# A change to a kernel

A Trainium2 kernel in raw Bass. Each change is traced through the code before it is run; then its result is given, and at the end why.

## The inputs

From the reference program:

~~~python
kernel_name = 'mk_prb_d1_jaxref_r8_9037d1'
_drawn_inputs = setup_inputs
def setup_inputs(seed: int=0):
    np.random.seed(seed)
    _w = jnp.asarray
    def _L0_attn_setup():
        import jax, jax.numpy as jnp
        import numpy as np
        EMBED_DIM = 128
        NUM_HEADS = 16
        HEAD_DIM = EMBED_DIM // NUM_HEADS
        BATCH = 2
        SEQ = 256
        NEG_INF = float('-inf')
        key = jax.random.key(seed)
        k1, k2, k3, k4, k5 = jax.random.split(key, 5)
        return {'query': jax.random.normal(k1, (BATCH, SEQ, EMBED_DIM), dtype=jnp.float32), 'key': jax.random.normal(k2, (BATCH, SEQ, EMBED_DIM), dtype=jnp.float32), 'value': jax.random.normal(k3, (BATCH, SEQ, EMBED_DIM), dtype=jnp.float32), 'in_proj_weight': jax.random.normal(k4, (3 * EMBED_DIM, EMBED_DIM), dtype=jnp.float32) * (1.0 / np.sqrt(EMBED_DIM)), 'out_proj_weight': jax.random.normal(k5, (EMBED_DIM, EMBED_DIM), dtype=jnp.float32) * (1.0 / np.sqrt(EMBED_DIM))}
    _L0_attn_in = _L0_attn_setup()
    def _L0_ffn_setup():
        import jax, jax.numpy as jnp
        import numpy as np
        H, I, E_ROUTED, TOP_K = (128, 352, 7, 2)
        B, S = (4, 256)
        def _expert(h, g, u, d):
            return jnp.einsum('...i,hi->...h', jax.nn.silu(h @ g.T) * (h @ u.T), d)
        key = jax.random.key(seed)
        ks = jax.random.split(key, 10)
        sc = 0.02
        return {'x': jax.random.normal(ks[0], (B, S, H), dtype=jnp.float32), 'sg': jax.random.normal(ks[1], (I, H), dtype=jnp.float32) * sc, 'su': jax.random.normal(ks[2], (I, H), dtype=jnp.float32) * sc, 'sd': jax.random.normal(ks[3], (H, I), dtype=jnp.float32) * sc, 'rg': jax.random.normal(ks[4], (E_ROUTED, I, H), dtype=jnp.float32) * sc, 'ru': jax.random.normal(ks[5], (E_ROUTED, I, H), dtype=jnp.float32) * sc, 'rd': jax.random.normal(ks[6], (E_ROUTED, H, I), dtype=jnp.float32) * sc, 'wr': jax.random.normal(ks[7], (E_ROUTED, H), dtype=jnp.float32) * sc, 'rb': jnp.zeros((E_ROUTED,), dtype=jnp.float32)}
    _L0_ffn_in = _L0_ffn_setup()
    _d = {'L0_attn_query': _L0_attn_in['query'], 'L0_attn_key': _L0_attn_in['key'], 'L0_attn_value': _L0_attn_in['value'], 'L0_attn_in_proj_weight': _L0_attn_in['in_proj_weight'], 'L0_attn_out_proj_weight': _L0_attn_in['out_proj_weight'], 'L0_ffn_sg': _L0_ffn_in['sg'], 'L0_ffn_su': _L0_ffn_in['su'], 'L0_ffn_sd': _L0_ffn_in['sd'], 'L0_ffn_rg': _L0_ffn_in['rg'], 'L0_ffn_ru': _L0_ffn_in['ru'], 'L0_ffn_rd': _L0_ffn_in['rd'], 'L0_ffn_wr': _L0_ffn_in['wr'], 'L0_ffn_rb': _L0_ffn_in['rb']}
    _x0 = _d['L0_attn_query']
    _d['L0_attn_query'] = jax.random.normal(jax.random.fold_in(jax.random.key(seed), 1), (16, 256, 128), dtype=_x0.dtype)
    del _x0
    return _d
def setup_inputs(seed=0):
    import zlib
    import numpy as np
    out = dict(_drawn_inputs(seed))
    spreads = {'L0_ffn_rb': (0.0, 0.8)}
    factors = {'L0_ffn_sg': 5.812,
     'L0_ffn_su': 5.644,
     'L0_ffn_sd': 5.678,
     'L0_ffn_rg': 8.0,
     'L0_ffn_ru': 8.0,
     'L0_ffn_rd': 8.0,
     'L0_ffn_wr': 8.0}
    for name, (base, spread) in spreads.items():
        noise = np.random.default_rng([zlib.crc32(name.encode()), seed]).standard_normal(out[name].shape)
        drawn = base * np.exp(spread * noise) if base else spread * noise
        out[name] = jnp.asarray(drawn.astype(out[name].dtype))
    for name, factor in factors.items():
        out[name] = (out[name] * factor).astype(out[name].dtype)
    return out
~~~

## The kernel

This version passes the check below. Parts that the changes do not touch are left out, as marked.

~~~python
from contextlib import ExitStack
import numpy as np
import concourse.bass as bass
from concourse import mybir
F32 = mybir.dt.float32
F32R = mybir.dt.float32r
BF16 = mybir.dt.bfloat16
I32 = mybir.dt.int32
U32 = mybir.dt.uint32
ALU = mybir.AluOpType
ACT = mybir.ActivationFunctionType
AX = mybir.AxisListType
NB, SEQ, EMB = 16, 256, 128
HEADS, HD = 16, 8
QUADS = 4
NQ = NB * QUADS
TILES = NB * SEQ // 128
EXPERTS, INNER = 8, 352
ROUTED, TOPK = EXPERTS - 1, 2
TS = 512
HS = TS // 2
UNITS = (TOPK * NB * SEQ + ROUTED * (HS - 1)) // HS
NH = UNITS - (UNITS - ROUTED) // 2 * 2
NF = (UNITS - NH) // 2
NR = NF + NH
NSH = NB * SEQ // TS
NT = NR + NSH
SUB = TS // 128
MT = 3
LIST = UNITS * HS
WHOLE = [r for r in range(NR) if r % 3 != 2 and r != NR - 1]
HALVES = [r for r in range(NR) if r not in WHOLE]
assert len(WHOLE) == NF and len(HALVES) == NH > ROUTED
def subs(r):
    return SUB if r in WHOLE else SUB // 2
def start(r):
    return TS * WHOLE.index(r) if r in WHOLE else TS * NF + HS * HALVES.index(r)
def scattered(r, ring):
    return sum(16 * subs(k) for k in range(r % ring, r + 1, ring))
EARLY = 2
def routed(i):
    return i - EARLY if EARLY <= i < EARLY + NR else None
def shared(i):
    return None if routed(i) is not None else i if i < EARLY else i - NR
def place(c):
    return c if c < EARLY else c + NR
def columns(i):
    return TS if routed(i) is None else 128 * subs(routed(i))
def loaded(i):
    return 0 if i < EARLY else min(i - EARLY, NR) + 1
ADDS = {6: [(0, 0)], 7: [(0, 1)], 8: [(1, 0)], 9: [(1, 1)], 10: [(2, 0)], 11: [(2, 1)], 12: [(3, 0)],
        13: [(3, 1), (4, 0)], 14: [(4, 1)], 15: [(5, 0)], 16: [(5, 1), (6, 0)], 17: [(6, 1)], 18: [(7, 0)],
        19: [(7, 1)]}
def added(u):
    return ADDS.get(u - MT * (EARLY + NR), ())
def turning(i):
    return 1 if columns(i) == TS else 0
def finished(u):
    i, m = divmod(u, MT)
    if m == 2 and i - 1 in (EARLY + NR - 1, NT - 1):
        return i - 1
    if m == (1 - turning(i) if i < NT else 0) and i >= 2 and i - 2 not in (EARLY + NR - 1, NT - 1):
        return i - 2
    return None
def attention_parts(c):
    if c < 2:
        return None, 0
    if c < 4:
        return c - 2, MT * (place(c - 2) + 1)
    if c < 6:
        return None, MT * place(c - 4) + 1
    return c - 4, MT * (place(c - 4) + 1)
PARTS = {EARLY + r: EARLY + k for k, r in enumerate((12, 13, 15, 16))}
# ... lines 74 to 82 left out
def updated(c):
    return max(ADDED[c, k] for k in range(TOPK))
def before(c, n):
    return max([0] + [m for m in (RESULT[c], *(ADDED[c, k] for k in range(TOPK))) if m < n])
WB = 3 * 128
WC = MT * WB
TPX = EXPERTS * INNER // 128
WT = 3 * 128
N_PREP = 4
GROUP = 4
NG = TILES // GROUP
NK = 6
ROW = EMB + 2
NXG, NYS, NYG = 7, 4, 4
R_MAX = 24
NEG = -1e30
LEAST = -3e38
SCALE = float(HD) ** -0.5
EPS = 1e-5
C_ID, C_MASK, C_LT, C_ONE, C_THR, C_IDX, C_TRI = 0, 128, 256, 384, 388, 404, 404 + 2 * NR
C_ROW = C_TRI + ROUTED * ROUTED + 1
C_DEC = C_ROW + TILES
C_ALL = C_DEC + ROUTED
S_IN, S_V, S_R, S_OUT, S_ALL = 0, 256, 384, 392, 520
HEAD = 384
PAIRS = ((0, 1), (2, 3))
# ... lines 109 to 124 left out
def expert_loads(e):
    t, c = divmod((e + 1) % EXPERTS * INNER, 128)
    if c == 0:
        return t, [(t + 2, 0, 96)], (96, 128)
    parts = [(t, c, 128)]
    if c > 32:
        parts.append((t + 3, 0, c - 32))
    return t + 1, parts, (c - 32, c)
LOADED = [sum(16 * (1 + 2 * len(expert_loads(k)[1])) for k in range(e % 2, e + 1, 2)) for e in range(EXPERTS)]
def build(nc, x_d, small_d, rb_d, w_d, const_d, out_d):
    with ExitStack() as ctx:
        def sb(name, shape, dt=F32):
            return ctx.enter_context(nc.sbuf_tensor("sb_" + name, shape, dt))
        def sem(name):
            return ctx.enter_context(nc.semaphore(name))
# ... lines 140 to 153 left out
        wd = nc.dram_tensor("wd", (EXPERTS * 128, 2 * WC), F32).ap()
        xs_d = nc.dram_tensor("xs", (LIST, ROW), F32).ap()
        ys_d = nc.dram_tensor("ys", (TOPK * NB * SEQ, EMB), F32).ap()
        qk_d = nc.dram_tensor("qk", (4 * HEADS * 32, 512), F32).ap()
        work = sb("work", [128, 5120])
        ring = sb("ring", [128, 5120], F32R)
        P = [work[:, 1536 * k:1536 * k + 1536] for k in range(2)]
        v_sb = [work[:, 3072 + 1024 * k:4096 + 1024 * k].rearrange("p (s h c) -> p s h c", s=2, h=HEADS)
                for k in range(2)]
        qk4 = [ring[:, 512 * k:512 * k + 512] for k in range(NK)]
        q4 = [qk4[k][:, 0:256] for k in range(NK)]
        k4 = [qk4[k][:, 256:512] for k in range(NK)]
        q4b = [ring[:, 512 * NK + 256 * k:512 * NK + 256 * k + 256] for k in range(2)]
        mexp = [sb(f"mexp{k}", [128, 2, 128], F32R) for k in range(3)]
        blockmax = sb("blockmax", [128, 4, 4])
        qk_h = [sb("qk_h", [128, 512], F32R)[:, :], ring[:, 3584:4096]]
        qk_l = [sb("qk_l", [128, 512], F32R)[:, :], ring[:, 4096:4608]]
        qk_f = sb("qk_f", [128, 512])
        ot = sb("ot", [128, 256])
        on = [sb(f"on{k}", [128, 2, 128]) for k in range(2)]
        xo = [sb(f"xo{k}", [128, 2, 4, 4, HD + 1]) for k in range(2)]
        rden = sb("rden", [128, 32])
        mask_b = sb("mask_b", [128, 128], BF16)
        ident_b = sb("ident_b", [128, 128], BF16)
        lt_b = sb("lt_b", [128, 128], BF16)
        ones_b = sb("ones_b", [128, 128], BF16)
        stats = sb("stats", [128, TILES, 6])
        mv = sb("mv", [128, TILES, 2])
        rstd = sb("rstd", [128, TILES])
        std = sb("std", [128, TILES])
        eps = sb("eps", [128, 1])
        busy = sb("busy", [128, 512], BF16)
        warm = sb("warm", [128, 3])
        ones = o_all[:, 1024:1024 + SUB * ROW]
        stage = [o_all[:, 1552 + WC * k:1552 + WC * (k + 1)] for k in range(2)]
        blocks = [buf.rearrange("p (t m c) -> p t m c", t=MT, m=3) for buf in stage]
        rt_buf = sb("rt_buf", [128, 7, 8 * TILES])
        r_a, r_b, r_c, _, _, _, cum = [rt_buf[:, k, :].rearrange("p (e t) -> p e t", t=TILES) for k in range(7)]
        r_s = sb("r_s", [128, 6, TILES])
        chosen = [rt_buf[:, k, :].bitcast(BF16)[:, 0:ROUTED * TILES] for k in (3, 5)]
        r_e = sb("r_e", [128, 13, 8])
        wt = sb("wt", [128, TILES])
        posu = sb("posu", [128, TOPK, TILES], U32)
        etab = sb("etab", [128, NR], I32)
        wb = [sb(f"wb{k}", [128, 2 * WC], F32R) for k in range(3)]
        xn_flat = xn_all[:, :, :].rearrange("p t e -> p (t e)")
        xg = [xn_flat[:, SUB * ROW * k:SUB * ROW * (k + 1)].rearrange("p (j e) -> p j e", j=SUB) for k in range(NXG)]
        v_flat = v_all[:, :, :].rearrange("p t e -> p (t e)")
        yst = [v_flat[:, 512 * k:512 * k + 512] for k in range(NYS)]
        s_b = [v_flat[:, 2048 + 512 * k:2560 + 512 * k] for k in range(2)]
        hf = [v_flat[:, 3072 + 512 * k:3584 + 512 * k] for k in range(2)]
        ysb = [work[:, 4096 + 512 * k:4608 + 512 * k] for k in range(2)]
        yg = [[work[:, 1024 * a + 512 * k:1024 * a + 512 * k + 512].rearrange("p (j e) -> p j e", j=SUB)
               for k in range(TOPK)] for a in range(NYG)]
        fr = [ring[:, 512 * k:512 * k + 512] for k in range(10)]
        hh, hl = [qk_h[0], qk_l[0]], fr[4:6]
        xth, xtl = fr[1:3], [fr[3], fr[6]]
        def attention(c):
            k = attention_parts(c)[0]
            if k is None:
                return (fr[7], fr[9]) if c % 2 == 0 else (fr[8], fr[0])
            return xh_all[:, k * TS:(k + 1) * TS], xl_all[:, k * TS:(k + 1) * TS]
        ids = xn_all[:, :, EMB].bitcast(U32)
        gains = xn_all[:, :, EMB + 1]
        ps = ctx.enter_context(nc.psum_tensor("ps", [128, 8, 512], F32))
        S = [ps[:, h, 0:HEAD] for h in range(4)]
        T = [ps[:, 4 + h % 2, 0:HEAD] for h in range(4)]
        J, X = ps[:, 6, :], ps[:, 7, :]
        negm = ps[:, PAIRS[1][1], HEAD:HEAD + 8].rearrange("p (h t) -> p h t", t=2)
        TX = [ps[:, 4 + k, 0:256] for k in range(3)]
        VB = [ps[:, 4 + k, 0:272] for k in range(3)]
        G, U, Y = [ps[:, k, :] for k in (0, 1)], [ps[:, k, :] for k in (2, 3)], [ps[:, k, :] for k in (4, 5)]
        XT, YT = ps[:, 6, :], ps[:, 7, :]
        def ub(u):
            return Y[1] if u == 2 else U[u % 2]
        s_in = [sem(f"s_in{k}") for k in range(NG)]
        s_sml = sem("s_sml")
        s_cst = sem("s_cst")
        s_rb = sem("s_rb")
        s_zero = sem("s_zero")
        s_prep = sem("s_prep")
        s_std = sem("s_std")
        names = ("pq pk hq hk lq lk S max0 max1 mhi mx Mt q4b ST ex sel PV OT T xc rc nm busy "
                 "xn xp xT xh xl V va lg tT oT wcp wlo wzg wsp rs var0 var rt rx selb id0 id1 cnts cnt pos tabs "
                 "split stz pad kzero kone mexp0 ones1 onesb vz v1 "
                 "G U s mul hh hl dn Yc YT yo xgT xth xtl oh ol ob out")
        s = {n: sem("s_" + n) for n in names.split()}
        s_qk = [sem(f"s_qk{k}") for k in range(NK)]
        s_one = sem("s_one")
        s_qd = [sem(f"s_qd{k}") for k in range(2)]
        s_wld = [sem(f"s_wld{k}") for k in range(2)]
        s_wd = [sem(f"s_wd{k}") for k in range(3)]
        s_disp = [sem(f"s_disp{k}") for k in range(2 * TOPK)]
        s_wb = [[sem(f"s_wb{k}_{m}") for m in range(MT)] for k in range(3)]
        s_xg = [sem(f"s_xg{k}") for k in range(NXG)]
        s_ys = [sem(f"s_ys{k}") for k in range(NYS)]
        s_yg = [sem(f"s_yg{k}") for k in range(NYG)]
        x_v = x_d.rearrange("b (s p) e -> p (b s) e", p=128)
        w_v = w_d.rearrange("p (t m c) -> p t m c", t=TPX, m=3)
        out_v = out_d.rearrange("b (s p) e -> p (b s) e", p=128)
        N_COUNT = (7, 11)
        N_ROUTE = (0, 1, 2, 3, 5, 6, 7, 9, 10, 11, 13, 14, 15, 17, 18, 19, 21, 29, 33)
        N_SEND = 23
        N_ZERO = LIST // TS
        STEPS = range(-12, NQ + 3)
        FRONT = {0: range(-12, -8), 2: range(-8, -4), 5: [-4], 7: [-3], 9: [-2], 11: [-1]}
        SENDS = TOPK * TILES
        def sent(n):
            return max(0, min(n, NQ - 2) - N_SEND + 1) * SENDS // (NQ - 1 - N_SEND)
        def emptied(n):
            free = [m for m in range(20) if m % 4 != 2 and m % 3 != 2]
            return 0 if n < -1 else N_ZERO - len(free) + sum(m <= n for m in free)
        N_TURN = [next(n for n in STEPS if sent(n) >= k * TILES // 2) + 4 for k in (1, 2)]
        def quad(n):
            return n // 4, n % 4
        def stored(b):
            return 80 * (b // 2 + 1)
        def isq(n):
            return 0 <= n < NQ
        def isb(b):
            return 0 <= b < NB
        def side_out(n):
            return ps[:, n % 4, 256:512] if n < -4 else X[:, 256:512]
        block = ctx.enter_context(nc.Block())
        @block.sync
        def _(sp):
            for k in range(NG):
                part = slice(GROUP * k, GROUP * k + GROUP)
                sp.dma_start(x_sb[:, part, :], x_v[:, part, :]).then_inc(s_in[k], 16)
                if k == 0:
                    sp.dma_start(const[:, :], const_d).then_inc(s_cst, 16)
                    sp.dma_start(small[:, :], small_d).then_inc(s_sml, 16)
            sp.dma_start(rb[:, :], rb_d.partition_broadcast(128)).then_inc(s_rb, 16)
            def load_expert(e):
                if e >= 2:
                    sp.wait_ge(s["wsp"], e - 1)
                else:
                    sp.wait_ge(s["stz"], e + 1)
                whole, parts, _ = expert_loads(e)
                sp.dma_start(blocks[e % 2][:, 0:2, :, :], w_v[:, whole:whole + 2, :, :]).then_inc(s_wld[e % 2], 16)
                for t, a, z in parts:
                    sp.dma_start(blocks[e % 2][:, 2, 0:2, a:z], w_v[:, t, 0:2, a:z]).then_inc(s_wld[e % 2], 16)
                    sp.dma_start(blocks[e % 2][a:z, 2, 2, :], w_v[a:z, t, 2, :]).then_inc(s_wld[e % 2], 16)
            def store_expert(e):
                sp.wait_ge(s["wsp"], e + 1)
                sp.dma_start(wd[128 * e:128 * e + 128, :], wb[e % 3][:, :].bitcast(F32)).then_inc(s_wd[e % 3], 16)
            def heads_rows(b, r, a, z):
                rows = qk_d[b % 4 * 512:b % 4 * 512 + 512, a:z]
                return rows.rearrange("(g x) c -> g x c", x=32)[:, HD * r:HD * r + HD, :]
            sp.wait_ge(s["kzero"], 1)
            sp.wait_ge(s["kone"], 1)
            for b in range(4):
                sp.dma_start(heads_rows(b, 3, 0, 512), qk_f[:, :]).then_inc(s_one, 16)
            for n in STEPS:
                b, j = quad(n)
                if j == 2 and isb(b + 3):
                    sp.wait_ge(s["lq"], b + 4)
                    sp.wait_ge(s["lk"], b + 4)
                    if isb(b - 1):
                        sp.wait_ge(s["ST"], 8 * b)
                    hi, lo = qk_h[(b + 3) % 2], qk_l[(b + 3) % 2]
                    for r, q, k in ((0, hi, hi), (1, lo, hi), (2, hi, lo)):
                        for a, z, src in ((0, 512, q),) if q is k else ((0, 256, q), (256, 512, k)):
                            sp.dma_start(heads_rows(b + 3, r, a, z),
                                         src[:, a:z].bitcast(F32)).then_inc(s_qd[(b + 3) % 2], 16)
                if isq(n + NK):
                    m = n + NK
                    sp.wait_ge(s_qd[m // 4 % 2], stored(m // 4))
                    if isq(n):
                        sp.wait_ge(s["ST"], 2 * n + 2)
                    else:
                        sp.wait_ge(s_one, 64)
                    row = m // 4 % 4 * 512 + m % 4 * 128
                    sp.dma_start(qk4[m % NK].bitcast(F32), qk_d[row:row + 128, :]).then_inc(s_qk[m % NK], 16)
                if (n + 4) % 3 == 0 and 0 <= (n + 4) // 3 < EXPERTS:
                    load_expert((n + 4) // 3)
                if (n - 2) % 3 == 0 and 0 <= (n - 2) // 3 < EXPERTS:
                    store_expert((n - 2) // 3)
                if n == -1:
                    sp.wait_ge(s["ones1"], 1)
                for k in range(emptied(n - 1), emptied(n)):
                    rows = xs_d[TS * k:TS * (k + 1), :].rearrange("(p j) e -> p (j e)", j=SUB)
                    sp.dma_start(rows, ones).then_inc(s_zero, 16)
            def load_weights(w):
                if w > NR + 1:
                    return
                if 1 <= w <= NR:
                    e = sp.value_load(etab[0:1, w - 1:w], min_val=0, max_val=ROUTED - 1)
                    rows = bass.ds(e * 128, 128)
                else:
                    rows = slice(ROUTED * 128, EXPERTS * 128)
                for m in range(MT):
                    if w >= 3:
                        sp.wait_ge(s["dn"], MT * (w - 4 + EARLY) + m + 1)
                    cols = slice(2 * WB * m, 2 * WB * (m + 1))
                    sp.dma_start(wb[w % 3][:, cols].bitcast(F32), wd[rows, cols]).then_inc(s_wb[w % 3][m], 16)
            def load_tokens(i):
                if i >= NR:
                    return
                if i >= NXG:
                    k = i - NXG
                    sp.wait_ge(s_ys[k % NYS], scattered(k, NYS))
                rows = xs_d[start(i):start(i) + 128 * subs(i), :].rearrange("(p j) e -> p j e", j=subs(i))
                sp.dma_start(xg[i % NXG][:, 0:subs(i), :], rows).then_inc(s_xg[i % NXG], 16)
            def load_results(c):
                if c >= NSH:
                    return
                if c >= NYG:
                    sp.wait_ge(s["ob"], updated(c - NYG))
                for k in range(TOPK):
                    row = k * NB * SEQ + TS * c
                    sp.dma_start(yg[c % NYG][k], ys_d[row:row + TS, :].rearrange("(p j) e -> p j e", j=SUB))\
                        .then_inc(s_yg[c % NYG], 16)
            sp.wait_ge(s["tabs"], 1)
            for k in range(3):
                sp.wait_ge(s_wd[k], 16 * len(range(k, EXPERTS, 3)))
            for w in range(3):
                load_weights(w)
            for sent_part in s_disp:
                sp.wait_ge(sent_part, TILES // 2 * 16)
            sp.wait_ge(s["lg"], NB)
            for r in range(3):
                load_tokens(r)
            for r in range(NR):
                load_tokens(r + 3)
                load_weights(r + 3)
            for r in range(NR - NYS, NR):
                sp.wait_ge(s_ys[r % NYS], scattered(r, NYS))
            for c in range(NYG):
                load_results(c)
            for c in range(NSH):
                load_results(c + NYG)
                sp.wait_ge(s["ob"], max(RESULT[c], updated(c)))
                sp.dma_start(out_v[:, SUB * c:SUB * c + SUB, :], x_sb[:, SUB * c:SUB * c + SUB, :]).then_inc(s["out"], 16)
            sp.wait_ge(s["out"], NSH * 16)
        @block.gpsimd
        def _(pool):
            pool.memset(qk_f[:, 0:256], 0.0).then_inc(s["kzero"], 1)
            pool.wait_ge(s_cst, 16)
            pool.tensor_copy(qk_f[:, 256:512], const[:, C_ONE:C_ONE + 1].to_broadcast([128, 256])).then_inc(s["kone"], 1)
            for buf in mexp:
                pool.memset(buf[:, :, :].bitcast(F32), 0.0).then_inc(s["mexp0"], 1)
            pool.memset(ones, 1.0).then_inc(s["ones1"], 1)
            for f in range(5, NB, 2):
                pool.wait_ge(s["rs"], f // 2 + 1)
                for t in (2 * f, 2 * f + 1):
                    last = pool.tensor_scalar(xn_all[:, t, 0:EMB], x_sb[:, t, :], mv[:, t, 0:1], rstd[:, t:t + 1],
                                              ALU.subtract, ALU.mult)
                last.then_inc(s["xp"], 1)
            for k, buf in enumerate(v_sb):
                pool.memset(buf, 0.0).then_inc(s["vz"], 1)
                pool.wait_ge(s["vz"], k + 1)
                pool.memset(buf[:, :, :, HD:HD + 1], 1.0).then_inc(s["v1"], 1)
            pool.memset(ones_b[:, :], 1.0).then_inc(s["onesb"], 1)
            def split_block(e, k):
                part, high, low = WB * k, 2 * WB * k, 2 * WB * k + WB
                if k == 0:
                    pool.wait_ge(s_wld[e % 2], LOADED[e])
                    if e >= 3:
                        pool.wait_ge(s_wd[e % 3], 16 * (e // 3))
                pool.tensor_copy(wb[e % 3][:, high:high + WB], stage[e % 2][:, part:part + WB]).then_inc(s["wcp"], 1)
                pool.wait_ge(s["wcp"], MT * e + k + 1)
                for c in range(0, WB, 128):
                    a, h, z = part + c, high + c, low + c
                    last = pool.tensor_tensor(wb[e % 3][:, z:z + 128], stage[e % 2][:, a:a + 128],
                                              wb[e % 3][:, h:h + 128].bitcast(F32), ALU.subtract)
                last.then_inc(s["wlo"], 1)
                if k < MT - 1:
                    return
                pool.wait_ge(s["wlo"], MT * e + MT)
                _, _, (a, z) = expert_loads(min(e + 2, EXPERTS - 1))
                pool.memset(blocks[e % 2][:, 2, 0:2, a:z], 0.0).then_inc(s["wzg"], 1)
                pool.wait_ge(s["wzg"], e + 1)
                pool.memset(blocks[e % 2][a:z, 2, 2, :], 0.0).then_inc(s["wsp"], 1)
                pool.wait_ge(s["wsp"], e + 1)
            def send(k, t):
                pool.indirect_dma_start(out=xs_d, out_offset=bass.IndirectOffsetOnAxis(ap=posu[:, k, t:t + 1], axis=0),
                                        in_=xn_all[:, t, :], in_offset=None)\
                    .then_inc(s_disp[(TILES * k + t) // (TILES // 2)], 16)
            def sends(first, last):
                for m in range(first, last):
                    if m == 0:
                        pool.wait_ge(s["id0"], 1)
                        pool.wait_ge(s["pos"], 1)
                        pool.wait_ge(s_zero, N_ZERO * 16)
                    if m in (TILES, 3 * TILES // 2):
                        pool.wait_ge(s["id1"], m * 2 // TILES - 1)
                    send(m // TILES, m % TILES)
            for n in STEPS:
                b, j = quad(n)
                between = max(sent(n - 1), sent(n) - 1)
                if isq(n):
                    for k, pair in enumerate(PAIRS[::-1]):
                        if k:
                            sends(sent(n - 1), between)
                        pool.wait_ge(s["ex"], 2 * n + k + 1)
                        o = P[n % 2][:, HEAD * pair[0]:HEAD * pair[0] + 512].rearrange("p (k q) -> p k q", q=128)
                        pool.affine_select(out=o, in_=o, compare_op=ALU.is_ge, fill=0.0, base=0,
                                           pattern=[[0, 4], [1, 128]], channel_multiplier=-1)\
                            .then_inc(s["sel"], 1)
                if 0 <= n + 1 < MT * EXPERTS:
                    split_block((n + 1) // MT, (n + 1) % MT)
                sends(between, sent(n))
            def attention_low(c):
                high, low = attention(c)
                pool.wait_ge(s["oh"], c + 1)
                pool.tensor_tensor(low, o_all[:, c * TS:(c + 1) * TS], high.bitcast(F32), ALU.subtract)\
                    .then_inc(s["ol"], 1)
            for c in range(EARLY):
                attention_low(c)
            for i in range(NR):
                if EARLY + i in PARTS:
                    attention_low(PARTS[EARLY + i])
                pool.wait_ge(s["yo"], i + 1)
                for j in range(subs(i)):
                    row = xg[i % NXG][:, j, EMB:EMB + 1].bitcast(U32)
                    pool.indirect_dma_start(out=ys_d, out_offset=bass.IndirectOffsetOnAxis(ap=row, axis=0),
                                            in_=yst[i % NYS][:, EMB * j:EMB * j + EMB], in_offset=None,
                                            bounds_check=TOPK * NB * SEQ - 1, oob_is_err=False)\
                        .then_inc(s_ys[i % NYS], 16)
            for i in range(EARLY + NR, NT):
                if i in PARTS:
                    attention_low(PARTS[i])
        @block.scalar
        def _(act):
            def load_table(k, function):
                act.activation(warm[:, k:k + 1], eps[:, :], function)
            act.wait_ge(s["var0"], 1)
            load_table(0, ACT.Sqrt)
            def deviations(k):
                act.wait_ge(s["var"], 2 * k + 2)
                part = slice(GROUP * k, GROUP * k + GROUP)
                act.activation(std[:, part], mv[:, part, 1], ACT.Sqrt, bias=eps[:, 0:1]).then_inc(s_std, 1)
            def values(f):
                act.wait_ge(s["V"], f + 1)
                both = VB[f % 3].rearrange("p (t c) -> p t c", t=2)
                act.activation(v_all[:, 2 * f:2 * f + 2, :], both[:, :, 0:128], ACT.Copy)
                act.activation(logit[:, :, 2 * f:2 * f + 2], both[:, :, 128:136].rearrange("p t e -> p e t"),
                               ACT.Copy).then_inc(s["lg"], 1)
            def queries(m):
                if isq(m):
                    act.wait_ge(s["Mt"], m + 1)
                    if isq(m - 2):
                        act.wait_ge(s["ST"], 2 * m - 2)
                    act.activation(q4b[m % 2], J[:, 0:256], ACT.Copy).then_inc(s["q4b"], 1)
            def unscaled(n):
                c, j = quad(n)
                act.wait_ge(s["T"], n + 1)
                if j == 0 and c >= 2:
                    act.wait_ge(s["nm"], c - 1)
                view = X[:, 0:256].rearrange("p (t h c) -> p t h c", t=2, c=32)
                act.activation(xo[c % 2][:, :, j, :, :], view[:, :, :, 0:HD + 1], ACT.Copy).then_inc(s["xc"], 1)
            def step(n):
                b, j = quad(n)
                if isq(n - 2) and not isq(n):
                    unscaled(n - 2)
                if isq(n):
                    for k, pair in enumerate(PAIRS[::-1]):
                        if k and isq(n - 2):
                            unscaled(n - 2)
                        act.wait_ge(s["ST"], 2 * n + k + 1)
                        if isq(n - 2):
                            act.wait_ge(s["PV"], n - 1)
                        part = P[n % 2][:, HEAD * pair[0]:HEAD * pair[0] + 2 * HEAD]
                        act.activation(part.rearrange("p (k h q) -> p h k q", h=2, q=128),
                                       ps[:, 4:6, 0:HEAD].rearrange("p h (k q) -> p h k q", q=128), ACT.Exp,
                                       scale=SCALE).then_inc(s["ex"], 1)
                        if n == 0 and k == 0:
                            queries(1)
                if j in (0, 1) and isb(b + 3):
                    act.wait_ge(s["pk" if j else "pq"], b + 4)
                    if isb(b + 1):
                        act.wait_ge(s_qd[(b + 1) % 2], stored(b + 1))
                    act.activation(qk_h[(b + 3) % 2][:, 256 * j:256 * j + 256], side_out(n), ACT.Copy)\
                        .then_inc(s["hk" if j else "hq"], 1)
                if j == 2 and isb(b - 1):
                    act.wait_ge(s["tT"], b)
                    if b == 5:
                        act.wait_ge(s_zero, N_ZERO * 16)
                    if b == 7:
                        act.wait_ge(s["wsp"], EXPERTS)
                    act.activation(o_all[:, (b - 1) * SEQ:b * SEQ], side_out(n), ACT.Copy).then_inc(s["oT"], 1)
                if n in N_COUNT:
                    k = N_COUNT.index(n)
                    act.wait_ge(s["cnts"], k + 1)
                    act.activation(rt_buf[:, 1 - k, 0:ROUTED * TILES], side_out(n)[:, 0:ROUTED * TILES], ACT.Copy)\
                        .then_inc(s["cnt"], 1)
                if isq(n - 1):
                    act.wait_ge(s["PV"], n)
                    if isq(n + 2):
                        act.wait_ge(s["Mt"], n + 3)
                    if isq(n - 2):
                        act.wait_ge(s["T"], n - 1)
                    act.activation(ot[:, :], J[:, 256:512], ACT.Copy).then_inc(s["OT"], 1)
                if n >= 0:
                    queries(n + 2)
                if j == 0 and isb(b):
                    act.wait_ge(s["lg"], b + 1)
                    act.wait_ge(s["v1"], 2)
                    if b >= 2:
                        act.wait_ge(s["PV"], 4 * (b - 1))
                    act.activation(v_sb[b % 2][:, :, :, 0:HD],
                                   v_all[:, 2 * b:2 * b + 2, :].rearrange("p s (h d) -> p s h d", h=HEADS), ACT.Copy)\
                        .then_inc(s["va"], 1)
                if n == 2:
                    act.wait_ge(s["rt"], 3)
                    act.activation(r_a[:, 0:ROUTED, :], r_b[:, 0:ROUTED, :], ACT.Exp).then_inc(s["rx"], 1)
                if n == NQ - 1:
                    load_table(2, ACT.Silu)
            deviations(0)
            deviations(1)
            def high_tokens(f):
                act.wait_ge(s["xT"], f + 1)
                act.activation(xh_all[:, f * SEQ:(f + 1) * SEQ], TX[f % 3], ACT.Copy).then_inc(s["xh"], 1)
            high_tokens(0)
            for f in range(NB):
                if f + 1 < NB:
                    high_tokens(f + 1)
                if f % 2 and f // 2 + 2 < NG:
                    deviations(f // 2 + 2)
                values(f)
                for n in FRONT.get(f, ()):
                    step(n)
            queries(0)
            load_table(1, ACT.Exp)
            def attention_high(c):
                if c >= EARLY:
                    act.wait_ge(s["dn"], attention_parts(c)[1])
                act.activation(attention(c)[0], o_all[:, c * TS:(c + 1) * TS], ACT.Copy).then_inc(s["oh"], 1)
            for n in range(NQ):
                step(n)
                if n in (NQ - 3, NQ - 2):
                    attention_high(n - NQ + 3)
            def gate(u):
                act.wait_ge(s["G"], u + 1)
                if u >= 2:
                    act.wait_ge(s["mul"], u - 1)
                z = columns(u // MT)
                act.activation(s_b[u % 2][:, 0:z], G[u % 2][:, 0:z], ACT.Silu).then_inc(s["s"], 1)
            def high(u):
                act.wait_ge(s["mul"], u + 1)
                if u >= 2:
                    act.wait_ge(s["dn"], u - 1)
                z = columns(u // MT)
                act.activation(hh[u % 2][:, 0:z], hf[u % 2][:, 0:z], ACT.Copy).then_inc(s["hh"], 1)
            def tokens_high(i):
                r = routed(i)
                if r is None:
                    return
                act.wait_ge(s["xgT"], r + 1)
                if r >= 2:
                    act.wait_ge(s["U"], MT * (i - 1))
                z = columns(i)
                act.activation(xth[r % 2][:, 0:z], XT[:, 0:z], ACT.Copy).then_inc(s["xth"], 1)
            def result(i):
                act.wait_ge(s["dn"], MT * (i + 1))
                if i >= 2:
                    act.wait_ge(s["YT"], i - 1)
                z = columns(i)
                act.activation(ysb[i % 2][:, 0:z], Y[i % 2][:, 0:z], ACT.Copy).then_inc(s["Yc"], 1)
            act.wait_ge(s["va"], NB)
            for u in range(NT * MT + 3):
                i, m = u // MT, u % MT
                sooner = m == 2 and finished(u) is not None
                if sooner:
                    result(i - 1)
                if u < NT * MT:
                    gate(u)
                if u == 0:
                    step(NQ)
                if u == 2:
                    step(NQ + 1)
                if u == 4:
                    step(NQ + 2)
                if i + 1 < NT and m == turning(i):
                    tokens_high(i + 1)
                if m == 0 and i in PARTS:
                    attention_high(PARTS[i])
                if m == 2 and i >= 1 and not sooner:
                    result(i - 1)
                if u < NT * MT:
                    high(u)
        @block.tensor
        def _(pe):
            def mm3(out, wh, wl, xh_, xl_, start, stop):
                pe.matmul(out, wh, xh_, start=start, stop=False, skip_group_check=True)
                pe.matmul(out, wh, xl_, start=False, stop=False, skip_group_check=True)
                return pe.matmul(out, wl, xh_, start=False, stop=stop, skip_group_check=True)
            def values(f):
                pe.wait_ge(s["xl"], f + 1)
                if f == 0:
                    pe.wait_ge(s["split"], 2)
                for t in range(2):
                    cols = slice(f * SEQ + 128 * t, f * SEQ + 128 * t + 128)
                    for k, (lh, w) in enumerate(((xh_all, small_h), (xl_all, small_h), (xh_all, small_l))):
                        last = pe.matmul(VB[f % 3][:, 136 * t:136 * t + 136], lh[:, cols], w[:, S_V:S_R + 8],
                                         start=(t == 0 and k == 0), stop=(k == 2), skip_group_check=True)
                last.then_inc(s["V"], 1)
            def bank_read(n):
                b, j = quad(n)
                if j == 0 and isb(b + 3):
                    pe.wait_ge(s["lq"], b + 4)
                if j == 1 and isb(b + 3):
                    pe.wait_ge(s["lk"], b + 4)
                if j == 2 and isb(b - 1):
                    pe.wait_ge(s["oT"], b)
                if n in N_COUNT:
                    pe.wait_ge(s["cnt"], N_COUNT.index(n) + 1)
            def has_side(n):
                b, j = quad(n)
                return j in (0, 1) and isb(b + 3) or j == 2 and isb(b - 1) or n in N_COUNT
            def side(n):
                b, j = quad(n)
# ... lines 667 to 674 left out
                if j == 2 and isb(b - 1):
# ... lines 676 to 678 left out
                    last.then_inc(s["tT"], 1)
                if n in N_COUNT:
                    pe.wait_ge(s["selb"], 2)
                    pe.wait_ge(s["onesb"], 1)
                    counted = (ones_b, lt_b)[N_COUNT.index(n)]
                    for k, choice in enumerate(chosen):
                        last = pe.matmul(out[:, 0:ROUTED * TILES], counted[:, :], choice, start=(k == 0),
                                         stop=(k == 1), skip_group_check=True)
                    last.then_inc(s["cnts"], 1)
            def rows_of(h):
                return slice(32 * h, 32 * h + 32)
            def t0(n, h):
                k, q = k4[n % NK][rows_of(h), 0:128], q4b[n % 2][rows_of(h), :]
                return pe.matmul(T[h][:, 128:HEAD], k, q, start=True, stop=True, skip_group_check=True)
            def t1(n, h):
                k, q = k4[n % NK][rows_of(h), 128:256], q4b[n % 2][rows_of(h), 128:256]
                return pe.matmul(T[h][:, 0:128], k, q, start=True, stop=True, skip_group_check=True)
            def s1(m, h):
                q, k = q4[m % NK][rows_of(h), 128:256], k4[m % NK][rows_of(h), :]
                return pe.matmul(S[h][:, 0:256], q, k, start=True, stop=False, skip_group_check=True)
            def s0(m, h):
                q, k = q4[m % NK][rows_of(h), 0:128], k4[m % NK][rows_of(h), 0:128]
                return pe.matmul(S[h][:, 256:HEAD], q, k, start=False, stop=False, skip_group_check=True)
            def masked(h):
                out = S[h][:, 128:HEAD].rearrange("p (k c) -> p k c", k=2)
                return pe.matmul(out, ident_b[:, :], mask_b[:, :].unsqueeze(1).to_broadcast([128, 2, 128]),
                                 start=False, stop=True, skip_group_check=True)
# ... lines 706 to 731 left out
            def maxima(m):
                pe.wait_ge(s["mx"], m + 1)
                if m:
                    pe.wait_ge(s["q4b"], m)
                for t in range(2):
                    pe.matmul(J[:, 128 * t:128 * t + 128], mexp[m % 3][:, 1 - t, :], ident_r[:, :],
                              start=(t == 0), stop=False, skip_group_check=True)
                pe.matmul(J[:, 0:256], ident_r[:, :], q4[m % NK], start=False, stop=True,
                          skip_group_check=True).then_inc(s["Mt"], 1)
# ... lines 741 to 780 left out
            def tokens_across(f):
                if f < 4:
                    pe.wait_ge(s["xn"], f + 1)
                elif f % 2:
                    pe.wait_ge(s["xp"], (f - 3) // 2)
                else:
                    pe.wait_ge(s["xn"], 4 + (f - 2) // 2)
                if f >= 3:
                    pe.wait_ge(s["lg"], f - 2)
                for t in range(2):
                    last = pe.transpose(TX[f % 3][:, 128 * t:128 * t + 128], xn_all[:, 2 * f + t, 0:EMB], ident)
                last.then_inc(s["xT"], 1)
            def idle(count):
                for _ in range(count):
                    pe.matmul(X[:, :], busy[:, 0:128], busy[:, :], start=True, stop=True, skip_group_check=True)
# ... lines 796 to 821 left out
            def weights(u, k):
                a = 2 * WB * (u % MT) + 128 * k
                buf = wb[loaded(u // MT) % 3]
                return buf[:, a:a + 128], buf[:, a + WB:a + WB + 128]
            def weights_in(u):
                w = loaded(u // MT)
                pe.wait_ge(s_wb[w % 3][u % MT], 16 * (w // 3 + 1))
            def tokens(i):
                r, c = routed(i), shared(i)
                if r is not None:
                    return xth[r % 2][:, 0:columns(i)], xtl[r % 2][:, 0:columns(i)]
                return xh_all[:, c * TS:(c + 1) * TS], xl_all[:, c * TS:(c + 1) * TS]
            def half(u, out, k, ev):
                i = u // MT
                mm3(out[:, 0:columns(i)], *weights(u, k), *tokens(i), True, True).then_inc(s[ev], 1)
            def gate_up(u):
# ... lines 838 to 842 left out
                if u == 2:
                    pe.wait_ge(s["ex"], 2 * NQ)
                    half(u, ub(u), 1, "U")
                pe.wait_ge(s["s"], u - 1)
                half(u, G[u % 2], 0, "G")
                if u > 2:
                    pe.wait_ge(s["mul"], u - 1)
                    half(u, ub(u), 1, "U")
            for n in range(NQ + 1):
                step(n)
                if n == NQ - 3:
                    pe.wait_ge(s["max0"], NQ)
                    pe.wait_ge(s["mx"], NQ)
                    weights_in(0)
                    half(0, ub(0), 1, "U")
                if n == NQ - 2:
                    half(0, G[0], 0, "G")
                if n == NQ - 1:
                    weights_in(1)
                    half(1, ub(1), 1, "U")
# ... lines 863 to 879 left out
            def tokens_in(i):
                r = routed(i)
                if r is None:
                    return
                pe.wait_ge(s_xg[r % NXG], 16 * (r // NXG + 1))
                if r:
                    pe.wait_ge(s["xtl"], r)
                for k in range(subs(r)):
                    last = pe.transpose(XT[:, 128 * k:128 * k + 128], xg[r % NXG][:, k, 0:EMB], ident)
                last.then_inc(s["xgT"], 1)
            def result_out(i):
                pe.wait_ge(s["Yc"], i + 1)
                if i:
                    if routed(i - 1) is not None:
                        pe.wait_ge(s["yo"], routed(i - 1) + 1)
                    else:
                        pe.wait_ge(s["ob"], RESULT[shared(i - 1)])
                for k in range(columns(i) // 128):
                    last = pe.transpose(YT[:, 128 * k:128 * k + 128], ysb[i % 2][:, 128 * k:128 * k + 128], ident)
                last.then_inc(s["YT"], 1)
            for u in range(NT * MT + 3):
# ... lines 901 to 903 left out
                if u == 2:
                    step(NQ + 1)
                if u == 4:
                    step(NQ + 2)
                    pe.wait_ge(s["OT"], NQ)
                    pe.wait_ge(s["q4b"], NQ)
                if i + 1 < NT and m == turning(i):
                    tokens_in(i + 1)
                if 2 <= u < NT * MT + 2:
                    down(u - 2)
                if u == MT + 2:
                    pe.wait_ge(s["xc"], NQ)
                    pe.wait_ge(s["oT"], NB)
                if finished(u) is not None:
                    result_out(finished(u))
        @block.vector
        def _(dve):
            def statistics(k):
                part = range(GROUP * k, GROUP * k + GROUP)
                dve.wait_ge(s_in[k], 16)
                for t in part:
                    last = dve.bn_stats(stats[:, t, :], x_sb[:, t, :])
                last.then_inc(s["var"], 1)
                dve.wait_ge(s["var"], 2 * k + 1)
                for t in part:
                    last = dve.bn_aggr(mv[:, t, :], stats[:, t, :])
                last.then_inc(s["var"], 1)
# ... lines 931 to 943 left out
            def routing():
                n = ROUTED
                cnt = 0
                def rt(ins):
                    nonlocal cnt
                    cnt += 1
                    ins.then_inc(s["rt"], 1)
                    dve.wait_ge(s["rt"], cnt)
                def over(ap):
                    return ap.unsqueeze(1).to_broadcast([128, n, TILES])
                def summed(out, ap):
                    rt(dve.tensor_reduce(out, ap[:, 0:n, :].rearrange("p e t -> p t e"), AX.X, ALU.add))
                def largest(out, ap):
                    rt(dve.tensor_reduce(out, ap[:, 0:n, :].rearrange("p e t -> p t e"), AX.X, ALU.max))
                a, b, c = r_a[:, 0:n, :], r_b[:, 0:n, :], r_c[:, 0:n, :]
                first, second = [choice.rearrange("p (e t) -> p e t", t=TILES) for choice in chosen]
# ... lines 960 to 994 left out
                dve.wait_ge(s["cnt"], 1)
                rt(dve.tensor_tensor_scan(sums, counts, counts, 0.0, ALU.add, ALU.max))
                rt(dve.tensor_tensor(total, ends, past, ALU.subtract))
                yield
# ... lines 999 to 1044 left out
                rt(dve.tensor_reduce(rt_buf[:, 4, 0:2 * NR], ended.rearrange("p (i e) -> p i e", e=n), AX.X, ALU.add))
                rt(dve.tensor_tensor(holds[0], holds[0], holds[1], ALU.min))
                dve.tensor_scalar(etab[:, :], holds[0], float(n - 1), None, ALU.min).then_inc(s["tabs"], 1)
                yield
            def scaled(c):
                dve.wait_ge(s["xc"], 4 * c + 4)
                if c:
                    dve.wait_ge(s["nm"], c)
                sums = xo[c % 2][:, :, :, :, :].rearrange("p t j h c -> p (t j h) c")
                dve.reciprocal(rden[:, :], sums[:, :, HD]).then_inc(s["rc"], 1)
                dve.wait_ge(s["rc"], c + 1)
                if c >= 2:
                    dve.wait_ge(s["tT"], c - 1)
                dve.tensor_tensor(on[c % 2][:, :, :].rearrange("p t (j d) -> p (t j) d", d=HD), sums[:, :, 0:HD],
                                  rden[:, :].unsqueeze(2).to_broadcast([128, 32, HD]), ALU.mult).then_inc(s["nm"], 1)
            route = routing()
            def step(n):
# ... lines 1062 to 1065 left out
                def maximum(half):
                    a, b = PAIRS[half]
                    dve.wait_ge(s["S"], 2 * m + half + 1)
                    if half == 0 and m:
                        dve.wait_ge(s["mx"], m)
                    dve.tensor_reduce(blockmax[:, a:b + 1, 0:3],
                                      ps[:, a:b + 1, 0:HEAD].rearrange("p h (k c) -> p h k c", c=128),
                                      AX.X, ALU.max).then_inc(s[("max0", "max1")[half]], 1)
                def negative():
                    for name in ("max0", "max1"):
# ... lines 1076 to 1080 left out
                    if m == 0:
                        dve.wait_ge(s["pad"], 1)
                    dve.tensor_reduce(slots[:, :, :, R_MAX], pairs, AX.X, ALU.max, negate=True)
                    dve.tensor_reduce(negm, pairs, AX.X, ALU.max, negate=True).then_inc(s["mhi"], 1)
                    dve.wait_ge(s["mhi"], m + 1)
                    dve.tensor_tensor(slots[:, :, :, R_MAX + 1], negm, slots[:, :, :, R_MAX].bitcast(F32),
# ... lines 1087 to 1089 left out
                if j == 2 and 1 <= b < NB:
                    scaled(b - 1)
                if n == NQ + 1:
                    scaled(NB - 1)
                if n in N_ROUTE:
                    next(route)
                if isq(m):
# ... lines 1097 to 1121 left out
            def low_tokens(f):
                cols = slice(f * SEQ, (f + 1) * SEQ)
                dve.wait_ge(s["xh"], f + 1)
                dve.tensor_tensor(xl_all[:, cols], TX[f % 3], xh_all[:, cols].bitcast(F32), ALU.subtract)\
                    .then_inc(s["xl"], 1)
# ... lines 1127 to 1136 left out
            for f in range(NB):
# ... lines 1138 to 1146 left out
                for n in FRONT.get(f, ()):
                    step(n)
            for n in range(NQ + 1):
                step(n)
            def tokens_low(i):
                r = routed(i)
                if r is None:
                    return
                dve.wait_ge(s["xth"], r + 1)
                z = columns(i)
                dve.tensor_tensor(xtl[r % 2][:, 0:z], XT[:, 0:z], xth[r % 2][:, 0:z].bitcast(F32), ALU.subtract).then_inc(s["xtl"], 1)
            def product(u):
                dve.wait_ge(s["s"], u + 1)
                dve.wait_ge(s["U"], u + 1)
                if u >= 2:
                    dve.wait_ge(s["hh"], u - 1)
                    dve.wait_ge(s["hl"], u - 1)
                z = columns(u // MT)
                dve.tensor_tensor(hf[u % 2][:, 0:z], ub(u)[:, 0:z], s_b[u % 2][:, 0:z], ALU.mult).then_inc(s["mul"], 1)
            def low(u):
                dve.wait_ge(s["hh"], u + 1)
                if u >= 2:
                    dve.wait_ge(s["dn"], u - 1)
                z = columns(u // MT)
                dve.tensor_tensor(hl[u % 2][:, 0:z], hf[u % 2][:, 0:z], hh[u % 2][:, 0:z].bitcast(F32),
                                  ALU.subtract).then_inc(s["hl"], 1)
# ... lines 1173 to 1193 left out
            def add(c, k):
                nonlocal updates
                rows = x_sb[:, SUB * c:SUB * c + SUB, :]
                dve.wait_ge(s_yg[c % NYG], 16 * TOPK * (c // NYG + 1))
                if before(c, ADDED[c, k]):
                    dve.wait_ge(s["ob"], before(c, ADDED[c, k]))
                dve.tensor_tensor(rows, yg[c % NYG][k], rows, ALU.add).then_inc(s["ob"], 1)
                updates += 1
                assert updates == ADDED[c, k]
            for u in range(NT * MT + 3):
                i, m = u // MT, u % MT
                if u == 2:
                    step(NQ + 1)
                if u < NT * MT:
                    product(u)
# ... lines 1209 to 1218 left out
def kernel(**inputs):
# ... lines 1220 to 1236 left out
    aps = [nc.dram_tensor(k, a.shape, F32, kind="ExternalInput").ap() for k, a in arrays.items()]
    out = nc.dram_tensor("out", (NB, SEQ, EMB), F32, kind="ExternalOutput").ap()
# ... lines 1239 to 1241 left out
~~~

## The check

Each version is built for the chip and then run in the instruction-level simulator with its race detector on. The run must end, and the outputs must be finite and agree with the reference within bounds. A version can fail by a data race, a semaphore race, a deadlock, NaN or inf, wrong values, a read of memory that it has not written, or a refusal by the build. The simulator fills memory that was never written with NaN and refuses most reads of bytes that still belong to an earlier tile.

## Change 1, to the kernel above

~~~diff
--- before.py
+++ after.py
@@ -251,15 +251,15 @@
         x_v = x_d.rearrange("b (s p) e -> p (b s) e", p=128)
         w_v = w_d.rearrange("p (t m c) -> p t m c", t=TPX, m=3)
         out_v = out_d.rearrange("b (s p) e -> p (b s) e", p=128)
-        N_COUNT = (7, 11)
-        N_ROUTE = (0, 1, 2, 3, 5, 6, 7, 9, 10, 11, 13, 14, 15, 17, 18, 19, 21, 29, 33)
-        N_SEND = 23
+        N_COUNT = (7, 14)
+        N_ROUTE = (1, 2, 3, 5, 6, 7, 9, 10, 11, 13, 14, 17, 18, 19, 21, 23, 25, 29, 33)
+        N_SEND = 26
         N_ZERO = LIST // TS
         STEPS = range(-12, NQ + 3)
         FRONT = {0: range(-12, -8), 2: range(-8, -4), 5: [-4], 7: [-3], 9: [-2], 11: [-1]}
-        SENDS = TOPK * TILES
+        SENDS, LATE = TOPK * TILES, 8
         def sent(n):
-            return max(0, min(n, NQ - 2) - N_SEND + 1) * SENDS // (NQ - 1 - N_SEND)
+            return max(0, min(n, NQ - 2) - N_SEND + 1) * (SENDS - LATE) // (NQ - 1 - N_SEND)
         def emptied(n):
             free = [m for m in range(20) if m % 4 != 2 and m % 3 != 2]
             return 0 if n < -1 else N_ZERO - len(free) + sum(m <= n for m in free)
@@ -454,6 +454,7 @@
                 if 0 <= n + 1 < MT * EXPERTS:
                     split_block((n + 1) // MT, (n + 1) % MT)
                 sends(between, sent(n))
+            sends(SENDS - LATE, SENDS)
             def attention_low(c):
                 high, low = attention(c)
                 pool.wait_ge(s["oh"], c + 1)
@@ -555,7 +556,7 @@
                     act.activation(v_sb[b % 2][:, :, :, 0:HD],
                                    v_all[:, 2 * b:2 * b + 2, :].rearrange("p s (h d) -> p s h d", h=HEADS), ACT.Copy)\
                         .then_inc(s["va"], 1)
-                if n == 2:
+                if n == 3:
                     act.wait_ge(s["rt"], 3)
                     act.activation(r_a[:, 0:ROUTED, :], r_b[:, 0:ROUTED, :], ACT.Exp).then_inc(s["rx"], 1)
                 if n == NQ - 1:
~~~

### Trace

1. The diff in order.
   - `N_COUNT` goes from (7, 11) to (7, 14). It gates the count matmuls in `side`, the waits in `bank_read`, and the scalar copy to `rt_buf`. It touches X (bank 7) and `cnts`, `cnt`.
   - `N_ROUTE` is a new list of steps for `next(route)` on the vector queue.
   - `N_SEND` goes from 23 to 26, `LATE = 8` is new, and `sent` is rescaled. These touch the scatters, `s_disp`, and `N_TURN`.
   - On gpsimd, `sends(SENDS - LATE, SENDS)` is added after the step loop.
   - On scalar, the Exp on `r_a` moves from n == 2 to n == 3, with wait `rt` 3 and increment `rx`.

2. Length of `N_ROUTE`. Old: 0,1,2,3,5,6,7,9,10,11,13,14,15,17,18,19,21,29,33, which is 19 entries. New: 1,2,3,5,6,7,9,10,11,13,14,17,18,19,21,23,25,29,33, again 19. The generator is resumed the same number of times.

3. Arithmetic of `sent`. NQ = 64, SENDS = 64, SENDS - LATE = 56, and NQ - 1 - N_SEND = 37.
   - n = 25 gives 0. n = 26 gives 56 // 37 = 1. n = 44 gives 19 * 56 // 37 = 28. n = 62 gives 37 * 56 // 37 = 56.
   - n = 63 to 66 are clamped by `min(n, NQ - 2)` and stay at 56.
   - The added call sends m = 56..63, so each m from 0 to 63 is sent once.

4. Does `s_disp` still reach its total? The index is m // 16, so m = 48..63 uses `s_disp[3]` for 16 sends, or 256. The sync queue waits `TILES // 2 * 16` = 256. The late call belongs to the same index and every count is met.

5. Could the row ids be rewritten too late or too early?
   - `N_TURN[0]` is the first n with `sent(n)` >= 16, plus 4. That is n = 36, since 11 * 56 // 37 = 16, so it equals 40.
   - `N_TURN[1]` is the first n with `sent(n)` >= 32, plus 4. That is n = 47, since 22 * 56 // 37 = 33, so it equals 51.
   - m = 32 is issued around n = 47 and waits `id1` >= 1. m = 48 is issued around n = 57 (32 * 56 // 37 = 48) and waits `id1` >= 2.
   - Both turn steps precede the sends that need them. The turning code itself is left out, in `step`.

6. The Exp move. Scalar waits `rt` >= 3 at n = 3. Generator resume index 2 was at n = 2 and is now at n = 3, so the move keeps pace with the routing. The wait on `rt` orders the read of `r_b`. The consumers of `rx` are in left-out lines of `routing`.

7. Could the first count stall? `side(7)` on the tensor engine waits `selb` >= 2. By n = 7 the old list had resumed indices 0..6, the new one 0..5. Which index raises `selb` is left out in `routing`, so nothing is concluded from it.

8. The second count, moved to n = 14. `quad(11)` = (2, 3), and j = 3 has no other side work: `has_side` lists j in (0, 1), j == 2, and `N_COUNT`. `quad(14)` = (3, 2), with j == 2 and `isb(2)` true. So step 14 already has side work: the transposes of attention block 2.

9. Where does each piece of side work land? `side_out(14)` is `X[:, 256:512]`, because n is not below -4. The scalar queue uses this same region twice at n = 14:
   - `act.activation(o_all[:, (b - 1) * SEQ:b * SEQ], side_out(n), ACT.Copy)` after `act.wait_ge(s["tT"], b)`, with b = 3;
   - then the `N_COUNT` block, reading `side_out(n)[:, 0:ROUTED * TILES]`, 7 * 32 = 224 columns, after `cnts` >= 2.

   So both results are expected in bank 7, columns 256 onward.

10. Does the tensor queue separate the two productions? In `side`, the j == 2 branch ends with `last.then_inc(s["tT"], 1)`. The next printed lines are `if n in N_COUNT:`, `pe.wait_ge(s["selb"], 2)`, `pe.wait_ge(s["onesb"], 1)`, then `pe.matmul(out[:, 0:ROUTED * TILES], ...)` with `start=(k == 0)`. Nothing is left out between them. `selb` was already required to be 2 at step 7, and `onesb` is raised once by gpsimd early on; both are already met. Neither depends on the scalar copy of the transposes.

11. Could `bank_read` close it? It waits `oT` >= b when j == 2, here 3, and `cnt` >= 2 in the same call. If it ran for n = 14 before this count matmul, the `cnt` wait would need a scalar copy that itself waits for `cnts` >= 2, raised by this very matmul: a hang. It can therefore only protect the bank after the whole of `side(14)`. The call site is left out, but in the usable position it leaves the gap between the two writers open.

12. Following the gap. The third `tT` increment lets the scalar engine read X columns 256..511. The tensor engine goes straight on to the count matmul, which writes X columns 256..479 over the transposes. The only printed signal that this read finished and that can come before the count matmul is `oT`, and the tensor queue does not wait on it between these writes. This is a write against an unfinished read on another engine, and also a shared bank and quadrant. The Trainium skill's PSUM page says that two engines accessing one bank and quadrant at once collide, and that the hardware does not arbitrate. If the matmul wins, `o_all` for block 2 would also hold counts in place of attention.

13. At the old n = 11 the neighbours were side steps 10 and 12, so each side product had a step to itself and `bank_read` separated them. The old layout did not contain this pair.

14. Late sends against their neighbours: the gpsimd queue proceeds to `attention_low`, which waits `oh`. The scalar queue raises this from steps 61 and 62 without needing gpsimd's late sends, so no cycle appears there.

15. Weighing. The unordered PE write and ACT read of X at n = 14 exist on every schedule and precede all sends. A hang through `selb` in step 7 would come earlier, but rests on unseen lines. Wrong values in `o_all` would follow the same overlap, but the race detector should report first. Forecast: a data race in PSUM bank 7 at step 14.

Verdict before the run: it fails with a data race (chance of passing: 4 in 100).

### Result

The version failed with a data race.

~~~text
PsumBankConflict: PSUM bank conflict (core 0): Activation READ(ps) and the earlier PE WRITE(ps) both use PSUM bank 7, partitions 0-31, and nothing orders them: the earlier instruction is PE instruction #760 and engine Activation is only synchronized with PE instructions through #758.
Prior Instruction I-5240 :  PE Matmult out=[dt.float32@ps_set+3840:[[4096, 128], [1, 224]]] in=[dt.bfloat16@sb_rt_buf_set+2560:[[3584, 128], [1, 224]], dt.bfloat16@sb_lt_b_set:[[128, 128], [1, 128]]] start_tensor_calc=False stop_tensor_calc=True tile_size=(128, 128) tile_position=(0, 0)  update:S[s_cnts]++1
Current Instruction I-2520 : ACT Activation wait:S[s_tT]>=3 out=[dt.float32@sb_o_all_set+512:[[4096, 128], [1, 256]]] in=[dt.float32@ps_set+3840:[[4096, 128], [1, 256]], 0, 1, 0] func=ActivationFunctionType.Copy  update:S[s_oT]++1
~~~

## Trying a fix

Step 12 found it: PE #760 is the `lt_b` count matmul (`s_cnts`), the `s_tT` >= 3 Activation the block-2 copy, both on bank 7. Synchronization through #758 covers the transposes only. The count needs a j == 3 step, with likely `cnt` consumers kept later.

~~~diff
--- before.py
+++ after.py
@@ -252,6 +252,6 @@
         w_v = w_d.rearrange("p (t m c) -> p t m c", t=TPX, m=3)
         out_v = out_d.rearrange("b (s p) e -> p (b s) e", p=128)
-        N_COUNT = (7, 14)
-        N_ROUTE = (1, 2, 3, 5, 6, 7, 9, 10, 11, 13, 14, 17, 18, 19, 21, 23, 25, 29, 33)
+        N_COUNT = (7, 15)
+        N_ROUTE = (1, 2, 3, 5, 6, 7, 9, 10, 11, 13, 17, 18, 19, 21, 22, 23, 25, 29, 33)
         N_SEND = 26
         N_ZERO = LIST // TS
~~~

Step 15 has j == 3, so the count is its only side work, as at steps 7 and 11. `N_ROUTE` keeps 19 entries: index 10 moves from 14 to 17, past the later count, and index 16 stays at 25, before `N_SEND`. The remaining risk is a left-out routing stage waiting for `cnt` 2 before step 15, or a hidden fault among the late sends. Both look less likely than a pass. Chance of passing: 82 in 100.

The patched version passed the check.

The run confirms the cure in simulation; the patched version was not run on a chip. The two jobs now fall in different steps. Given up: an earlier count and places of routing indices 10 to 14. "The count needs a j == 3 step" is too strong: a wait for `oT` between the jobs could also order them. The later `N_ROUTE` entries rest on a guess at left-out lines, and no run tested them alone.

## Why change 1 failed

The deciding rule is in the message: two engines may not use one bank and the same partitions with nothing ordering them. The Trainium skill's PSUM page agrees. Before the change, `quad(11)` = (2, 3) gave the second count a step with no other side product. A run on a chip could therefore go wrong as well, by a collision or by counts replacing attention values, since the matmul also overwrites the data (not run).

The trace in hindsight. Steps 8 to 12 decided it.

Step 5 is one step off in "m = 48 is issued around n = 57": `sent(57)` = 48 covers m = 0..47, and m = 48 goes out at n = 58, where `sent` is 49. Its wait for `id1` is unaffected.

The `selb` stall left open in step 7 did not occur: the second count matmul comes after that wait on the PE queue. The late sends of steps 3, 4 and 14 and the Exp move of step 6 remain in the patched version. Step 5 rested on left-out turning code, and steps 11 and 13 on the unprinted call site of `bank_read`.

To carry over. When a job is moved to another pipeline step, work out which other jobs that step already runs, and check whether two engines then use one PSUM bank and quadrant, at the same address or not, with nothing that orders them.
